# Token tower with convolution, spiking attention and top-two expert routing

A Trainium2 kernel in raw Bass, and a series of changes to it. Each change is traced through the code, then its result is given.

The kernel processes 16 sequences of 128 tokens in four groups of four. `front` sorts the stages of all groups by a start time plus a period per group, and every engine issues its own stages in that one order, with semaphores that count groups ordering reads and writes of the eight PSUM banks. Normalised rows are scattered from `stage` into the DRAM buffer `slots` by expert, and `rows_out` counts those scatters. The tile loop then loads 128 rows at a time into one of 16 `xt` buffers, runs the expert's two matmuls and scatters the results into `parts`. Finally the two expert results of each token are loaded back, weighted, added to `h0` and stored.

## The inputs

The reference program's inputs, by name, type and shape:

~~~text
x: int32 [16, 128]
mask_BS_f1_0: float32 [16, 128]
fside_BS_emb: float32 [16, 128]
L0_tok_pos: float32 [128, 128]
L0_tok_g1: float32 [128]
L0_tok_b1: float32 [128]
L0_tok_conv_w: float32 [3, 128, 256]
L0_tok_conv_b: float32 [256]
L0_tok_g2: float32 [128]
L0_tok_b2: float32 [128]
L0_attn_Wq: float32 [128, 128]
L0_attn_Wk: float32 [128, 128]
L0_attn_Wv: float32 [128, 128]
L0_ffn_Wr: float32 [128, 16]
L0_ffn_br: float32 [16]
L0_ffn_W1: float32 [16, 128, 256]
L0_ffn_b1: float32 [16, 256]
L0_ffn_W2: float32 [16, 256, 128]
L0_ffn_b2: float32 [16, 128]
~~~

## The kernel

This version passes the check below. Parts that the changes do not touch are left out, as marked.

~~~python
from contextlib import ExitStack
import concourse.bass as bass
from concourse import mybir
F32 = mybir.dt.float32
BF16 = mybir.dt.bfloat16
I32 = mybir.dt.int32
U32 = mybir.dt.uint32
ALU = mybir.AluOpType
ACT = mybir.ActivationFunctionType
AX_X = mybir.AxisListType.X
P = 128
LN_EPS = 1e-5
Q_THRESH = K_THRESH = 0.25
V_THRESH = 0.3
MASK_THRESH = 0.1
TOPK_FLOOR = 1e-9
TOPK = 2
RSQRT_SEED = float(0x5F3759DF)
ROW = 132
ROW_PLACE = 128
def tower_kernel(nc, x, emb, pos, g1, b1, conv_w, conv_b, g2, b2, Wq, Wk, Wv, Wr, br, W1, fb1, W2, fb2, out):
    SEQS, L = x.shape
    ROWS_EMB, D = emb.shape
    TAPS = conv_w.shape[0]
    EXPERTS, _, HID = W1.shape
    assert L == P and D == P and HID == 2 * P
    T = SEQS * L
    GS = 4
    GROUPS = SEQS // GS
    N = GS * L
    PAD = TAPS - 1
    REGION = T + P
    DUMMY = EXPERTS * REGION
    SLOTS = DUMMY + P
    FULL = TOPK * T // P
    TILES = FULL + EXPERTS
    U = 16
    assert TILES % U == 0
    NOWHERE = 1 << 20
    slots = nc.dram_tensor("slots", [SLOTS, ROW], F32).ap()
    parts = nc.dram_tensor("parts", [TOPK * T, D], F32).ap()
    with ExitStack() as ctx:
        def sb(name, shape, dt=F32):
            return ctx.enter_context(nc.sbuf_tensor(name, shape, dt))
        def sem(name):
            return ctx.enter_context(nc.semaphore(name))
        bank = [ctx.enter_context(nc.psum_tensor(f"bank{i}", [P, 512], F32)) for i in range(8)]
# ... lines 48 to 89 left out
        LNS = 4
# ... lines 91 to 128 left out
        act_hT = sb("act_hT", [P, 2, HID])
        y_sb = work_a[:].rearrange("p g (s d) -> p (g s) d", d=D)
        ids_in, emb_in, rows_in, conv_in, qkv_in = map(sem, ("ids_in", "emb_in", "rows_in", "conv_in", "qkv_in"))
        gb2_in, router_in, w1_in, w2_in, fb_in = map(sem, ("gb2_in", "router_in", "w1_in", "w2_in", "fb_in"))
        consts_ready = sem("consts_ready")
        pool_chain, dve_chain = sem("pool_chain"), sem("dve_chain")
        ids_ready, ids_spread, onehot_ready = map(sem, ("ids_ready", "ids_spread", "onehot_ready"))
        cols_psum, cols_ready, qkvT_psum, qkvT_ready = map(sem, ("cols_psum", "cols_ready", "qkvT_psum", "qkvT_ready"))
        x0_psum, x0_used = sem("x0_psum"), sem("x0_used")
        stats_ready = [sem(f"stats{i}_ready") for i in range(LNS)]
        ln_ready = [sem(f"ln{i}_ready") for i in range(LNS)]
        normed = [sem(f"normed{i}") for i in range(LNS)]
        xhatT_psum, x1T_ready, convg_psum, conva_psum = map(sem, ("xhatT_psum", "x1T_ready", "convg_psum", "conva_psum"))
        tanh_ready, a_ready, glu_ready, z_psum, scaled_ready, h0_ready = map(
            sem, ("tanh_ready", "a_ready", "glu_ready", "z_psum", "scaled_ready", "h0_ready"))
        xaT_psum, xaT_ready, qkv_psum, spikes_ready = map(sem, ("xaT_psum", "xaT_ready", "qkv_psum", "spikes_ready"))
        score_psum, routed_ready, attn_psum, h1_ready = map(sem, ("score_psum", "routed_ready", "attn_psum", "h1_ready"))
        xfT_psum, xfT_ready, logits_psum = map(sem, ("xfT_psum", "xfT_ready", "logits_psum"))
        logits_ready, shifted_ready, exp_ready, chosen_ready, rank_psum, slots_ready = map(
            sem, ("logits_ready", "shifted_ready", "exp_ready", "chosen_ready", "rank_psum", "slots_ready"))
        count_psum, count_ready, table_ready = map(sem, ("count_psum", "count_ready", "table_ready"))
        staged = sem("staged")
        rows_out, zeros_out, dummy_out = map(sem, ("rows_out", "zeros_out", "dummy_out"))
        xt_in = [sem(f"xt_in{i}") for i in range(U)]
        placed = [sem(f"placed{i}") for i in range(U)]
        t_xT_psum, t_xT, t_h_psum, t_h, t_act, t_actT_psum, t_actT, t_y_psum, t_y = map(
            sem, ("t_xT_psum", "t_xT", "t_h_psum", "t_h", "t_act", "t_actT_psum", "t_actT", "t_y_psum", "t_y"))
        parts_in = [sem(f"parts_in{g}") for g in range(GROUPS)]
        base_ready, stored = sem("base_ready"), sem("stored")
        scaled_y, y_out = [sem(f"scaled_y{g}") for g in range(GROUPS)], [sem(f"y_out{g}") for g in range(GROUPS)]
        def blocks(ap, s):
            return ap[:, s * P:(s + 1) * P]
        def by_seq(ap, n=P):
            return ap.rearrange("p (s n) -> p s n", n=n)
        EARLY = dict(x0=-2, weights=4, stats0=1, rsqrt0=3, ln0=5, xhatT=7, x1T=8, convg=9, conva=13, tanh=10, a=18)
        STAGES = dict(x1=13.5, glu=15, z=16, stats1=17, rsqrt1=17.1, ln1=19, scale=20, h0=20.5, stats2=21, rsqrt2=21.1, ln2=23, xaT=27, xaTout=27.2, qkv=28, spikes=29, score=31, mask=32, attn=33.5, h1out=33.7, stats3=34, rsqrt3=34.1, ln3=38, copy=43, xfT=38.5, xfTout=39, logits=39.5, logitsout=39.7, choose=41, rank=47, slot=49, scatter=53)
        EARLY_PERIOD, PERIOD = 13, 16
        def front(**program):
            order = [(start + EARLY_PERIOD * g, g, stage) for stage, start in EARLY.items() for g in range(GROUPS)]
            order += [(start + PERIOD * g, g, stage) for stage, start in STAGES.items() for g in range(GROUPS)]
            for _, g, stage in sorted(order):
                if stage in program:
                    program[stage](g)
        def norm_at(which, g):
            return slice(which * GROUPS + g, which * GROUPS + g + 1)
        def rsqrt(dve, link, at):
# ... lines 175 to 204 left out
        TILE_STEPS = dict(load_expert=0, turn_x=0, evacuate_x=0, first=1, add_b1=1, gelu=2, turn_act=3,
                          evacuate_act=3, second=4, add_b2=4)
        def experts(**program):
            for step in range(TILES + max(TILE_STEPS.values())):
                for name, run in program.items():
                    if 0 <= step - TILE_STEPS[name] < TILES:
                        run(step - TILE_STEPS[name])
        def experts_of(eng):
            of = {}
            def load_expert(j):
                if j < FULL:
                    e = eng.value_load(tile_w[0:1, j:j + 1], min_val=0, max_val=EXPERTS - 1)
                    of[j] = bass.ds(e, 1)
                else:
                    of[j] = slice(j - FULL, j - FULL + 1)
            return load_expert, of.__getitem__
        def flat(ap):
            return ap.rearrange("p o n -> p (o n)")
        work = dict(xhat=work_b, tanh=work_c, a=work_d, glu=work_a, zhat=work_b, scaled=work_c, xa=work_a, xaT=work_b, xfT=work_d)
        def zero_fill(eng, e):
            n = eng.value_load(count_i[0:1, e:e + 1], min_val=0, max_val=T)
            eng.dma_start(slots[bass.ds(n + e * REGION, P), :], zero_rows[:]).then_inc(zeros_out, 16)
        block = ctx.enter_context(nc.Block())
        @block.sync
        def _(sp):
            sp.dma_start(ids_i[:], x).then_inc(ids_in, 16)
            sp.dma_start(emb_sb[:], emb).then_inc(emb_in, 16)
            sp.dma_start(pos_sb[:], pos).then_inc(emb_in, 16)
            for i, row in enumerate((g1, b1, conv_b[0:D], conv_b[D:2 * D])):
                sp.dma_start(rows4[i:i + 1, :], row.rearrange("(o n) -> o n", o=1)).then_inc(rows_in, 16)
            sp.dma_start(convw_sb[:], conv_w.rearrange("w i o -> i w o")).then_inc(conv_in, 16)
            for i, w in enumerate((Wq, Wk, Wv)):
                sp.dma_start(wqkv[:, i, :], w).then_inc(qkv_in, 16)
            sp.dma_start(g2_bc[:], g2.partition_broadcast(P)).then_inc(gb2_in, 16)
            sp.dma_start(b2_bc[:], b2.partition_broadcast(P)).then_inc(gb2_in, 16)
            sp.dma_start(wr_sb[:], Wr).then_inc(router_in, 16)
            sp.dma_start(br_row[:], br.rearrange("(o n) -> o n", o=1)).then_inc(router_in, 16)
            sp.dma_start(w1_sb[:], W1.rearrange("e d h -> d e h")).then_inc(w1_in, 16)
            sp.dma_start(w2_sb[:], W2.rearrange("e (c p) d -> p e c d", p=P)).then_inc(w2_in, 16)
            sp.dma_start(fb1_bc[:].rearrange("p e h -> p (e h)"),
                         fb1.rearrange("e h -> (e h)").partition_broadcast(P)).then_inc(fb_in, 16)
            sp.dma_start(fb2_bc[:].rearrange("p e d -> p (e d)"),
                         fb2.rearrange("e d -> (e d)").partition_broadcast(P)).then_inc(fb_in, 16)
            sp.wait_ge(consts_ready, 2)
            sp.dma_start(slots[DUMMY:DUMMY + P, :], zero_rows[:]).then_inc(dummy_out, 16)
            sp.wait_ge(count_ready, 1)
            for e in range(EXPERTS // 2):
                zero_fill(sp, e)
            sp.wait_ge(table_ready, 1)
            sp.wait_ge(dummy_out, 16)
            sp.wait_ge(rows_out, 16 * TOPK * SEQS)
            for j in range(TILES):
                u = j % U
                if j < FULL:
                    row = sp.value_load(tile_row[0:1, j:j + 1], min_val=0, max_val=DUMMY)
                else:
                    row = sp.value_load(tail_row[0:1, j - FULL:j - FULL + 1], min_val=0, max_val=DUMMY - P)
                if j == FULL:
                    sp.wait_ge(zeros_out, 16 * EXPERTS)
                if j >= U:
                    sp.wait_ge(placed[u], 16 * (j // U))
                sp.dma_start(xt[:, u, :], slots[bass.ds(row, P), :]).then_inc(xt_in[u], 16)
            for u in range(U):
                sp.wait_ge(placed[u], 16 * (TILES // U))
            both = parts.rearrange("(k b p) d -> k p b d", k=TOPK, p=P)
            for g in range(GROUPS):
                for k, buf in enumerate((work_a, work_b)):
                    sp.dma_start(by_seq(buf[:, g, :]), both[k, :, g * GS:(g + 1) * GS, :]).then_inc(parts_in[g], 16)
            tokens = out.rearrange("b t d -> t b d")
            for g in range(GROUPS):
                sp.wait_ge(y_out[g], 1)
                sp.dma_start(tokens[:, g * GS:(g + 1) * GS, :],
                             by_seq((work_c, work_b)[g % 2][:, g, :])).then_inc(stored, 16)
            sp.wait_ge(stored, 16 * GROUPS)
        @block.gpsimd
        def _(pool):
            done = [0]
            def link(ins):
                done[0] += 1
                ins.then_inc(pool_chain, 1)
                pool.wait_ge(pool_chain, done[0])
            link(pool.memset(ident[:], 0.0))
            pool.iota(part_id[:], pattern=[[0, 1]], base=0, channel_multiplier=1, allow_small_or_imprecise_dtypes=True)
            link(pool.affine_select(out=ident[:], in_=ident[:], compare_op=ALU.not_equal, fill=1.0, base=0,
                                    pattern=[[-1, P]], channel_multiplier=1))
            pool.tensor_copy(ident_b[:], ident[:]).then_inc(consts_ready, 1)
            pool.memset(x1T[:, :, :, 0:PAD], 0.0)
            pool.memset(ones_b[:], 1.0)
            pool.memset(ones_row[:], 1.0)
            pool.memset(zero_rows[:], 0.0)
            pool.memset(zeros_e[:], 0.0)
            pool.memset(causal[:], 1.0)
            pool.memset(stage[:, :, :, :, D:], 0.0)
            link(pool.memset(chosen_sum[:, 0, :], 0.0))
            pool.affine_select(out=causal[:], in_=causal[:], compare_op=ALU.is_ge, fill=0.0, base=0,
# ... lines 300 to 302 left out
            pool.iota(expert_id[:], pattern=[[1, EXPERTS]], base=0, channel_multiplier=0,
                      allow_small_or_imprecise_dtypes=True)
            pool.iota(region_at[:], pattern=[[REGION, EXPERTS]], base=0, channel_multiplier=0,
                      allow_small_or_imprecise_dtypes=True)
# ... lines 307 to 313 left out
            def rsqrt_x0(g):
                if g >= 1:
                    pool.wait_ge(stats_ready[0], g + 1)
                    rsqrt_pool(pool, link, norm_at(0, g)).then_inc(ln_ready[0], 1)
            def scale_g2(g):
                if g == 0:
                    pool.wait_ge(gb2_in, 32)
                pool.wait_ge(normed[1], g + 1)
                pool.tensor_tensor(by_seq(work["scaled"][:, g, :]), by_seq(work["zhat"][:, g, :]),
                                   g2_bc[:].unsqueeze(1).broadcast_to([P, GS, D]), ALU.mult).then_inc(scaled_ready, 1)
            def scatter_rows(g):
                pool.wait_ge(staged, g + 1)
                pool.wait_ge(slots_ready, g + 1)
                for s in range(GS):
                    for k in range(TOPK):
                        pool.indirect_dma_start(
                            out=slots, out_offset=bass.IndirectOffsetOnAxis(
                                ap=slot_of[:, g, k, s:s + 1].bitcast(U32), axis=0),
                            in_=stage[:, k, g, s, :], in_offset=None).then_inc(rows_out, 16)
            front(rsqrt0=rsqrt_x0, scale=scale_g2, scatter=scatter_rows)
            last_place = pool.to_reg(TOPK * T - 1)
            for j in range(TILES):
                u = j % U
                pool.wait_ge(t_y, j + 1)
                pool.indirect_dma_start(
                    out=parts, out_offset=bass.IndirectOffsetOnAxis(ap=xt[:, u, ROW_PLACE:ROW_PLACE + 1].bitcast(U32), axis=0),
                    in_=y_sb[:, u, :], in_offset=None, bounds_check=last_place,
                    oob_is_err=False).then_inc(placed[u], 16)
            pool.wait_ge(base_ready, 1)
            for g in range(1, GROUPS, 2):
                pool.wait_ge(scaled_y[g], 1)
                link(pool.tensor_tensor(work_a[:, g, :], work_d[:, g, :], h0[:, g, :], ALU.add))
                pool.tensor_tensor(work_b[:, g, :], work_a[:, g, :], work_c[:, g, :], ALU.add).then_inc(y_out[g], 1)
        @block.scalar
        def _(act):
            def weights(g):
                if g == 0:
                    act.wait_ge(cols_psum, 1)
                    act.activation(cols4[:, 0:2], bank[7][:, 0:2], ACT.Copy)
                    act.activation(cols4[:, 2:4], bank[7][:, 2:4], ACT.Copy, scale=0.5).then_inc(cols_ready, 1)
                    act.wait_ge(qkvT_psum, 1)
                    act.activation(wqkvT[:].rearrange("p w n -> p (w n)"), bank[6][:, 0:3 * D],
                                   ACT.Copy).then_inc(qkvT_ready, 1)
                    act.wait_ge(cols_ready, 1)
            def normalise(g, which, src, dst):
                act.wait_ge(ln_ready[which], g + 1)
                at = which * GROUPS + g
                for s in range(GS):
                    last = act.activation(dst[s], src[s], ACT.Identity, scale=rs_work[:, 8, at, s:s + 1],
                                          bias=rs_work[:, 9, at, s:s + 1])
                last.then_inc(normed[which], 1)
            def parts_of(buf, g):
                return [blocks(buf[:, g, :], s) for s in range(GS)]
            def norm_x0(g):
                normalise(g, 0, [blocks(bank[0], s) for s in range(GS)], parts_of(work["xhat"], g))
            def evacuate_x1T(g):
                act.wait_ge(xhatT_psum, g + 1)
                act.activation(x1T[:, g, :, PAD:], by_seq(bank[0][:]), ACT.Identity, scale=cols4[:, 0:1],
                               bias=cols4[:, 1:2]).then_inc(x1T_ready, 1)
            def gate_tanh(g):
                act.wait_ge(convg_psum, g + 1)
                act.activation(work["tanh"][:, g, :], bank[2][:], ACT.Tanh, scale=0.5,
                               bias=cols4[:, 3:4]).then_inc(tanh_ready, 1)
            def gate_a(g):
                act.wait_ge(conva_psum, g + 1)
                act.activation(work["a"][:, g, :], bank[3][:], ACT.Identity, scale=0.5,
                               bias=cols4[:, 2:3]).then_inc(a_ready, 1)
            def norm_z(g):
                normalise(g, 1, [blocks(bank[1], s) for s in range(GS)], parts_of(work["zhat"], g))
            def norm_h0(g):
                normalise(g, 2, parts_of(h0, g), parts_of(work["xa"], g))
            def evacuate_xaT(g):
                act.wait_ge(xaT_psum, g + 1)
                act.activation(work["xaT"][:, g, :], bank[1][:], ACT.Copy).then_inc(xaT_ready, 1)
            def evacuate_h1(g):
                act.wait_ge(attn_psum, g + 1)
                act.activation(h1[:, g, :], bank[4][:], ACT.Copy).then_inc(h1_ready, 1)
            def norm_h1(g):
                normalise(g, 3, parts_of(h1, g), [stage[:, 0, g, s, 0:D] for s in range(GS)])
            def copy_rows(g):
                act.wait_ge(normed[3], g + 1)
                act.activation(stage[:, 1, g, :, 0:D], stage[:, 0, g, :, 0:D], ACT.Copy).then_inc(staged, 1)
            def evacuate_xfT(g):
                act.wait_ge(xfT_psum, g + 1)
                act.activation(work["xfT"][:, g, :], bank[6][:], ACT.Copy).then_inc(xfT_ready, 1)
            def copy_logits(g):
                act.wait_ge(logits_psum, g + 1)
                act.activation(logits[:, g * GS:(g + 1) * GS, :].rearrange("p s e -> p (s e)"),
                               bank[7][:, 0:GS * EXPERTS], ACT.Copy).then_inc(logits_ready, 1)
            front(weights=weights, ln0=norm_x0, x1T=evacuate_x1T, tanh=gate_tanh, a=gate_a, logitsout=copy_logits, ln1=norm_z, ln2=norm_h0, xaTout=evacuate_xaT, h1out=evacuate_h1, ln3=norm_h1,
                  copy=copy_rows, xfTout=evacuate_xfT)
            act.wait_ge(shifted_ready, 1)
            act.activation(exps[:], shifted[:], ACT.Exp)
            act.activation(top_exps[:], top_shifted[:], ACT.Exp).then_inc(exp_ready, 1)
# ... lines 408 to 410 left out
            def evacuate_x(j):
                b = j % 2
                act.wait_ge(t_xT_psum, j + 1)
                act.activation(xtT[:, b, :], bank[b][:, 0:P], ACT.Copy).then_inc(t_xT, 1)
            def gelu(j):
                b = j % 2
                act.wait_ge(t_h, j + 1)
                act.activation(act_h[:, b, :], hid[:, b, :], ACT.Gelu).then_inc(t_act, 1)
            def evacuate_act(j):
                b = j % 2
                act.wait_ge(t_actT_psum, j + 1)
                act.activation(act_hT[:, b, :], bank[4 + b][:, 0:HID], ACT.Copy).then_inc(t_actT, 1)
            experts(evacuate_x=evacuate_x, evacuate_act=evacuate_act, gelu=gelu)
            act.wait_ge(base_ready, 1)
            for g in range(1, GROUPS, 2):
                act.wait_ge(parts_in[g], 32)
                for s in range(GS):
                    act.activation(blocks(work_d[:, g, :], s), blocks(work_a[:, g, :], s), ACT.Identity,
                                   scale=w_top[:, g * GS + s, 0:1])
                    last = act.activation(blocks(work_c[:, g, :], s), blocks(work_b[:, g, :], s), ACT.Identity,
                                          scale=w_top[:, g * GS + s, 1:2])
                last.then_inc(scaled_y[g], 1)
        @block.vector
        def _(dve):
            done = [0]
            def link(ins):
                done[0] += 1
                ins.then_inc(dve_chain, 1)
                dve.wait_ge(dve_chain, done[0])
            dve.wait_ge(ids_in, 16)
            link(dve.tensor_scalar(ids_f[:, 0, :], ids_i[:], 0.0, float(ROWS_EMB), ALU.is_lt, ALU.mult))
# ... lines 442 to 449 left out
            def layer_stats(g, which, src):
                for s in range(GS):
                    last = dve.bn_stats(stats[:, which, g, s, :], blocks(src, s))
                link(last)
                for s in range(GS):
                    last = dve.bn_aggr(mean_var[:, which * GROUPS + g, s, :], stats[:, which, g, s, :])
                last.then_inc(stats_ready[which], 1)
            def scale_and_shift(which, g):
                dve.wait_ge(stats_ready[which], g + 1)
                rsqrt(dve, link, norm_at(which, g)).then_inc(ln_ready[which], 1)
            def stats_x0(g):
                if g == 1:
                    dve.wait_ge(consts_ready, 2)
                dve.wait_ge(x0_psum, g + 1)
                layer_stats(g, 0, bank[0])
            def rsqrt_x0(g):
                if g == 0:
                    scale_and_shift(0, g)
            def glu(g):
                dve.wait_ge(tanh_ready, g + 1)
                dve.wait_ge(a_ready, g + 1)
                dve.scalar_tensor_tensor(out=work["glu"][:, g, :], in0=work["tanh"][:, g, :], scalar=1.0,
                                         in1=work["a"][:, g, :], op0=ALU.add, op1=ALU.mult).then_inc(glu_ready, 1)
            def stats_z(g):
                dve.wait_ge(z_psum, g + 1)
                layer_stats(g, 1, bank[1])
            def rsqrt_z(g):
                scale_and_shift(1, g)
            def make_h0(g):
                dve.wait_ge(scaled_ready, g + 1)
                dve.tensor_tensor(by_seq(h0[:, g, :]), by_seq(work["scaled"][:, g, :]),
                                  b2_bc[:].unsqueeze(1).broadcast_to([P, GS, D]), ALU.add).then_inc(h0_ready, 1)
            def stats_h0(g):
                dve.wait_ge(h0_ready, g + 1)
                layer_stats(g, 2, h0[:, g, :])
            def rsqrt_h0(g):
                scale_and_shift(2, g)
            def spikes(g):
                dve.wait_ge(qkv_psum, g + 1)
                dve.tensor_scalar(spike_q[:, g, :], bank[4][:], Q_THRESH, None, ALU.is_ge)
                dve.tensor_scalar(spike_k[:, g, :], bank[5][:], K_THRESH, None, ALU.is_ge)
                dve.tensor_scalar(spike_v[:, g, :], bank[6][:], V_THRESH, None, ALU.is_ge).then_inc(spikes_ready, 1)
            def route_mask(g):
                dve.wait_ge(score_psum, g + 1)
                dve.scalar_tensor_tensor(out=by_seq(routed[:, g, :]), in0=by_seq(bank[5][:]), scalar=MASK_THRESH,
                                         in1=causal[:].unsqueeze(1).broadcast_to([P, GS, P]), op0=ALU.is_gt,
                                         op1=ALU.mult).then_inc(routed_ready, 1)
            def stats_h1(g):
                dve.wait_ge(h1_ready, g + 1)
                layer_stats(g, 3, h1[:, g, :])
            def rsqrt_h1(g):
                scale_and_shift(3, g)
            def by_expert(ap):
                return ap.rearrange("p (s e) -> p s e", e=EXPERTS)
# ... lines 504 to 524 left out
            def slots_of(g):
                dve.wait_ge(rank_psum, g + 1)
                link(dve.tensor_tensor(rank_of[:, g, :, :], chosen[:, g, :, :],
                                       bank[7][:, 64:64 + GS * EXPERTS].unsqueeze(1)
                                       .broadcast_to([P, TOPK, GS * EXPERTS]), ALU.mult))
                link(dve.tensor_reduce(slot_f[:, g, :], rank_of[:, g, :, :].rearrange("p k (s e) -> p (k s) e", e=EXPERTS),
                                       AX_X, ALU.add))
                dve.tensor_copy(slot_of[:, g, :, :].rearrange("p k s -> p (k s)"),
                                slot_f[:, g, :]).then_inc(slots_ready, 1)
# ... lines 534 to 565 left out
            link(dve.tensor_tensor(top_probs[:], top_exps[:],
                                   w_work[:, 1, :].unsqueeze(2).broadcast_to([P, GROUPS * GS, TOPK]), ALU.mult))
            link(dve.tensor_tensor(w_work[:, 2, :], top_probs[:, :, 0], top_probs[:, :, 1], ALU.add))
            link(dve.tensor_scalar(w_work[:, 3, :], w_work[:, 2, :], TOPK_FLOOR, None, ALU.max))
            link(dve.reciprocal(w_work[:, 4, :], w_work[:, 3, :]))
            dve.tensor_tensor(w_top[:], top_probs[:],
                                   w_work[:, 4, :].unsqueeze(2).broadcast_to([P, GROUPS * GS, TOPK]),
                                   ALU.mult).then_inc(base_ready, 1)
            dve.wait_ge(table_ready, 1)
            dve.wait_ge(fb_in, 32)
            load_expert, expert_of = experts_of(dve)
            def add_b1(j):
                b = j % 2
                dve.wait_ge(t_h_psum, j + 1)
                dve.tensor_tensor(hid[:, b, :], bank[2 + b][:, 0:HID], flat(fb1_bc[:, expert_of(j), :]),
                                  ALU.add).then_inc(t_h, 1)
            def add_b2(j):
                u, b = j % U, j % 2
                dve.wait_ge(t_y_psum, j + 1)
                dve.tensor_tensor(y_sb[:, u, :], bank[6 + b][:, 0:D], flat(fb2_bc[:, expert_of(j), :]),
                                  ALU.add).then_inc(t_y, 1)
            experts(load_expert=load_expert, add_b2=add_b2, add_b1=add_b1)
            dve.wait_ge(base_ready, 1)
            for g in range(0, GROUPS, 2):
                dve.wait_ge(parts_in[g], 32)
                for s in range(GS):
                    last = dve.scalar_tensor_tensor(
                        out=blocks(work_d[:, g, :], s), in0=blocks(work_a[:, g, :], s), scalar=w_top[:, g * GS + s, 0:1],
                        in1=blocks(h0[:, g, :], s), op0=ALU.mult, op1=ALU.add)
                link(last)
                for s in range(GS):
                    last = dve.scalar_tensor_tensor(
                        out=blocks(work_c[:, g, :], s), in0=blocks(work_b[:, g, :], s), scalar=w_top[:, g * GS + s, 1:2],
                        in1=blocks(work_d[:, g, :], s), op0=ALU.mult, op1=ALU.add)
                last.then_inc(y_out[g], 1)
        @block.tensor
        def _(pe):
            pe.wait_ge(consts_ready, 1)
            pe.wait_ge(ids_ready, 1)
            for g in range(GROUPS):
                for s in range(GS):
                    b = g * GS + s
                    last = pe.matmul(blocks(bank[2 + g][0:ROWS_EMB, :], s),
                                     ident_b[0:SEQS, b:b + 1].broadcast_to([SEQS, ROWS_EMB]), ids_b[:],
                                     start=True, stop=True)
                last.then_inc(ids_spread, 1)
            def weights(g):
                if g == 0:
                    pe.wait_ge(onehot_ready, GROUPS)
                    pe.wait_ge(rows_in, 64)
                    pe.transpose(bank[7][:, 0:4], rows4[:], ident[0:4, 0:4]).then_inc(cols_psum, 1)
                    pe.wait_ge(qkv_in, 48)
                    for i in range(3):
                        last = pe.transpose(bank[6][:, i * D:(i + 1) * D], wqkv[:, i, :], ident[:])
                    last.then_inc(qkvT_psum, 1)
                    pe.wait_ge(consts_ready, 2)
            def turn(dst, src):
                for s in range(GS):
                    last = pe.transpose(blocks(dst, s), src[s], ident[:])
                return last
            def parts_of(buf, g):
                return [blocks(buf[:, g, :], s) for s in range(GS)]
            def lookup(g):
                if g == 0:
                    pe.wait_ge(emb_in, 32)
                if g >= 1:
                    pe.wait_ge(x1T_ready, g)
                pe.matmul(by_seq(bank[0][:]), ident[:], pos_sb[:].unsqueeze(1).broadcast_to([P, GS, D]),
                          start=True, stop=False)
                pe.wait_ge(onehot_ready, g + 1)
                for s in range(GS):
                    last = pe.matmul(blocks(bank[0], s), blocks(onehot[:, g, :], s), emb_sb[:], start=False,
                                     stop=(s == GS - 1))
                last.then_inc(x0_psum, 1)
            def turn_xhat(g):
                pe.wait_ge(normed[0], g + 1)
                turn(bank[0], parts_of(work["xhat"], g)).then_inc(xhatT_psum, 1)
            def conv(half, g, free, full):
                if g == 0:
                    pe.wait_ge(conv_in, 16)
                pe.wait_ge(x1T_ready, g + 1)
                if g >= 1:
                    pe.wait_ge(free, g)
                acc = bank[3 - half]
                for w in range(TAPS):
                    last = pe.matmul(by_seq(acc[:]), convw_sb[:, w, half * D:(half + 1) * D],
                                     x1T[:, g, :, w:w + L], start=(w == 0), stop=(w == TAPS - 1))
                last.then_inc(full, 1)
            def conv_gate(g):
                conv(1, g, tanh_ready, convg_psum)
            def conv_a(g):
                conv(0, g, a_ready, conva_psum)
            def add_x1(g):
                pe.wait_ge(x1T_ready, g + 1)
                if g >= 1:
                    pe.wait_ge(xaT_ready, g)
                for s in range(GS):
                    pe.matmul(blocks(bank[1], s), x1T[:, g, s, PAD:], ident[:], start=(s == 0), stop=False)
            def add_glu(g):
                pe.wait_ge(glu_ready, g + 1)
                for s in range(GS):
                    last = pe.matmul(blocks(bank[1], s), blocks(work["glu"][:, g, :], s), ident[:], start=False,
                                     stop=(s == GS - 1))
                last.then_inc(z_psum, 1)
            def turn_xa(g):
                pe.wait_ge(normed[2], g + 1)
                turn(bank[1], parts_of(work["xa"], g)).then_inc(xaT_psum, 1)
            def project(g):
                if g == 0:
                    pe.wait_ge(qkvT_ready, 1)
                pe.wait_ge(xaT_ready, g + 1)
                if g >= 1:
                    pe.wait_ge(h1_ready, g)
                    pe.wait_ge(xfT_ready, g)
                xaT = work["xaT"][:, g, :]
                pe.matmul(bank[4][:], wqkvT[:, 0, :], xaT, start=True, stop=True)
                pe.matmul(bank[5][:], wqkvT[:, 1, :], xaT, start=True, stop=True)
                for s in range(GS):
                    last = pe.matmul(blocks(bank[6], s), blocks(xaT, s), wqkvT[:, 2, :], start=True, stop=True)
                last.then_inc(qkv_psum, 1)
            def score(g):
                pe.wait_ge(spikes_ready, g + 1)
                for s in range(GS):
                    last = pe.matmul(blocks(bank[5], s), blocks(spike_k[:, g, :], s), blocks(spike_q[:, g, :], s),
                                     start=True, stop=True)
                last.then_inc(score_psum, 1)
                pe.matmul(bank[4][:], ident[:], h0[:, g, :], start=True, stop=False)
            def attend(g):
                pe.wait_ge(routed_ready, g + 1)
                for s in range(GS):
                    last = pe.matmul(blocks(bank[4], s), blocks(routed[:, g, :], s), blocks(spike_v[:, g, :], s),
                                     start=False, stop=(s == GS - 1))
                last.then_inc(attn_psum, 1)
            def turn_xf(g):
                pe.wait_ge(normed[3], g + 1)
                turn(bank[6], [stage[:, 0, g, s, 0:D] for s in range(GS)]).then_inc(xfT_psum, 1)
            def router(g):
                if g == 0:
                    pe.wait_ge(router_in, 32)
                pe.wait_ge(xfT_ready, g + 1)
                if g >= 1:
                    pe.wait_ge(slots_ready, g)
                pe.matmul(bank[7][:, 0:GS * EXPERTS].rearrange("p (s e) -> p s e", e=EXPERTS), ones_row[:],
                          br_row[:].unsqueeze(1).broadcast_to([1, GS, EXPERTS]), start=True, stop=False)
                for s in range(GS):
                    last = pe.matmul(bank[7][:, s * EXPERTS:(s + 1) * EXPERTS], blocks(work["xfT"][:, g, :], s),
                                     wr_sb[:], start=False, stop=(s == GS - 1))
                last.then_inc(logits_psum, 1)
            def rank(g):
                pe.wait_ge(chosen_ready, 2 * g + 1)
                ranks = bank[7][:, 64:64 + GS * EXPERTS]
                pe.matmul(ranks.rearrange("p (s e) -> p s e", e=EXPERTS), ones_row[:],
                          region_at[0:1, :].unsqueeze(1).broadcast_to([1, GS, EXPERTS]), start=True, stop=False)
                pe.matmul(ranks, before_b[:], chosen_b[:, g, :], start=False, stop=False)
                for s in range(GS - 1):
                    behind = GS - 1 - s
                    pe.matmul(ranks[:, (s + 1) * EXPERTS:].rearrange("p (s e) -> p s e", e=EXPERTS), ones_b[:],
                              chosen_b[:, g, s * EXPERTS:(s + 1) * EXPERTS].unsqueeze(1)
                              .broadcast_to([P, behind, EXPERTS]), start=False, stop=False)
                pe.matmul(ranks.rearrange("p (s e) -> p s e", e=EXPERTS), ones_b[:],
                          chosen_sum[:, g, :].unsqueeze(1).broadcast_to([P, GS, EXPERTS]),
                          start=False, stop=True).then_inc(rank_psum, 1)
                if g == GROUPS - 1:
                    pe.wait_ge(slots_ready, GROUPS)
                    pe.matmul(bank[7][:, 128:128 + EXPERTS], ones_b[:], chosen_sum[:, GROUPS, :],
                              start=True, stop=True).then_inc(count_psum, 1)
            front(weights=weights, x0=lookup, xhatT=turn_xhat, convg=conv_gate, conva=conv_a, x1=add_x1, z=add_glu, xaT=turn_xa, qkv=project, score=score, attn=attend,
                  xfT=turn_xf, logits=router, rank=rank)
# ... lines 734 to 737 left out
            def turn_x(j):
                u, b = j % U, j % 2
                pe.wait_ge(xt_in[u], 16 * (j // U + 1))
                pe.transpose(bank[b][:, 0:P], xt[:, u, 0:D], ident[:]).then_inc(t_xT_psum, 1)
            def first(j):
                b = j % 2
                pe.wait_ge(t_xT, j + 1)
                pe.matmul(bank[2 + b][:, 0:HID], xtT[:, b, :], flat(w1_sb[:, expert_of(j), :]),
                          start=True, stop=True).then_inc(t_h_psum, 1)
            def turn_act(j):
                b = j % 2
                pe.wait_ge(t_act, j + 1)
                for c in range(2):
                    last = pe.transpose(bank[4 + b][:, c * P:(c + 1) * P], act_h[:, b, c * P:(c + 1) * P], ident[:])
                last.then_inc(t_actT_psum, 1)
            def second(j):
                b = j % 2
                pe.wait_ge(t_actT, j + 1)
                if j == TILES - 1:
                    pe.wait_ge(t_y, j - 1)
                for c in range(2):
                    last = pe.matmul(bank[6 + b][:, 0:D], act_hT[:, b, c * P:(c + 1) * P],
                                     flat(w2_sb[:, expert_of(j), c, :]), start=(c == 0), stop=(c == 1))
                last.then_inc(t_y_psum, 1)
            experts(load_expert=load_expert, turn_x=turn_x, turn_act=turn_act, second=second, first=first)
_INS = ["x", "fside_BS_emb", "L0_tok_pos", "L0_tok_g1", "L0_tok_b1", "L0_tok_conv_w", "L0_tok_conv_b", "L0_tok_g2",
        "L0_tok_b2", "L0_attn_Wq", "L0_attn_Wk", "L0_attn_Wv", "L0_ffn_Wr", "L0_ffn_br", "L0_ffn_W1", "L0_ffn_b1",
        "L0_ffn_W2", "L0_ffn_b2"]
def kernel(**inputs):
# ... lines 767 to 772 left out
    for name in _INS:
        a = _np.ascontiguousarray(inputs[name])
        arrays[f"in_{name}_dram"] = a
        args.append(nc.dram_tensor(f"in_{name}_dram", a.shape, _mybir.dt.from_np(a.dtype), kind="ExternalInput").ap())
    args.append(nc.dram_tensor("out_0_dram", (16, 128, 128), _mybir.dt.float32, kind="ExternalOutput").ap())
# ... lines 778 to 781 left out
~~~

## The check

Each version is built for the chip and then run in the instruction-level simulator with its race detector on. The run must end, and the outputs must be finite and agree with the reference within bounds. A version can fail by a data race (a PSUM bank conflict among them), a semaphore race, a deadlock, NaN or inf, wrong values, a read of memory that it has not written, or a refusal by the build. The simulator fills memory that was never written with NaN and refuses most reads of bytes that still belong to an earlier tile.

## Change 1, to the kernel above

~~~diff
--- before.py
+++ after.py
@@ -154,8 +154,7 @@
         t_xT_psum, t_xT, t_h_psum, t_h, t_act, t_actT_psum, t_actT, t_y_psum, t_y = map(
             sem, ("t_xT_psum", "t_xT", "t_h_psum", "t_h", "t_act", "t_actT_psum", "t_actT", "t_y_psum", "t_y"))
         parts_in = [sem(f"parts_in{g}") for g in range(GROUPS)]
-        base_ready, stored = sem("base_ready"), sem("stored")
-        scaled_y, y_out = [sem(f"scaled_y{g}") for g in range(GROUPS)], [sem(f"y_out{g}") for g in range(GROUPS)]
+        base_ready, stored, scaled_y, y_out = map(sem, ("base_ready", "stored", "scaled_y", "y_out"))
         def blocks(ap, s):
             return ap[:, s * P:(s + 1) * P]
         def by_seq(ap, n=P):
@@ -252,13 +251,14 @@
                 zero_fill(sp, e)
             sp.wait_ge(table_ready, 1)
             sp.wait_ge(dummy_out, 16)
-            sp.wait_ge(rows_out, 16 * TOPK * SEQS)
             for j in range(TILES):
                 u = j % U
                 if j < FULL:
                     row = sp.value_load(tile_row[0:1, j:j + 1], min_val=0, max_val=DUMMY)
                 else:
                     row = sp.value_load(tail_row[0:1, j - FULL:j - FULL + 1], min_val=0, max_val=DUMMY - P)
+                if j == 0:
+                    sp.wait_ge(rows_out, 16 * TOPK * SEQS)
                 if j == FULL:
                     sp.wait_ge(zeros_out, 16 * EXPERTS)
                 if j >= U:
@@ -272,9 +272,9 @@
                     sp.dma_start(by_seq(buf[:, g, :]), both[k, :, g * GS:(g + 1) * GS, :]).then_inc(parts_in[g], 16)
             tokens = out.rearrange("b t d -> t b d")
             for g in range(GROUPS):
-                sp.wait_ge(y_out[g], 1)
+                sp.wait_ge(y_out, g + 1)
                 sp.dma_start(tokens[:, g * GS:(g + 1) * GS, :],
-                             by_seq((work_c, work_b)[g % 2][:, g, :])).then_inc(stored, 16)
+                             by_seq(work_a[:, g, :])).then_inc(stored, 16)
             sp.wait_ge(stored, 16 * GROUPS)
         @block.gpsimd
         def _(pool):
@@ -339,11 +339,6 @@
                     out=parts, out_offset=bass.IndirectOffsetOnAxis(ap=xt[:, u, ROW_PLACE:ROW_PLACE + 1].bitcast(U32), axis=0),
                     in_=y_sb[:, u, :], in_offset=None, bounds_check=last_place,
                     oob_is_err=False).then_inc(placed[u], 16)
-            pool.wait_ge(base_ready, 1)
-            for g in range(1, GROUPS, 2):
-                pool.wait_ge(scaled_y[g], 1)
-                link(pool.tensor_tensor(work_a[:, g, :], work_d[:, g, :], h0[:, g, :], ALU.add))
-                pool.tensor_tensor(work_b[:, g, :], work_a[:, g, :], work_c[:, g, :], ALU.add).then_inc(y_out[g], 1)
         @block.scalar
         def _(act):
             def weights(g):
@@ -422,14 +417,12 @@
                 act.activation(act_hT[:, b, :], bank[4 + b][:, 0:HID], ACT.Copy).then_inc(t_actT, 1)
             experts(evacuate_x=evacuate_x, evacuate_act=evacuate_act, gelu=gelu)
             act.wait_ge(base_ready, 1)
-            for g in range(1, GROUPS, 2):
+            for g in range(GROUPS):
                 act.wait_ge(parts_in[g], 32)
                 for s in range(GS):
-                    act.activation(blocks(work_d[:, g, :], s), blocks(work_a[:, g, :], s), ACT.Identity,
-                                   scale=w_top[:, g * GS + s, 0:1])
                     last = act.activation(blocks(work_c[:, g, :], s), blocks(work_b[:, g, :], s), ACT.Identity,
                                           scale=w_top[:, g * GS + s, 1:2])
-                last.then_inc(scaled_y[g], 1)
+                last.then_inc(scaled_y, 1)
         @block.vector
         def _(dve):
             done = [0]
@@ -586,18 +579,15 @@
                                   ALU.add).then_inc(t_y, 1)
             experts(load_expert=load_expert, add_b2=add_b2, add_b1=add_b1)
             dve.wait_ge(base_ready, 1)
-            for g in range(0, GROUPS, 2):
+            for g in range(GROUPS):
                 dve.wait_ge(parts_in[g], 32)
                 for s in range(GS):
                     last = dve.scalar_tensor_tensor(
                         out=blocks(work_d[:, g, :], s), in0=blocks(work_a[:, g, :], s), scalar=w_top[:, g * GS + s, 0:1],
                         in1=blocks(h0[:, g, :], s), op0=ALU.mult, op1=ALU.add)
                 link(last)
-                for s in range(GS):
-                    last = dve.scalar_tensor_tensor(
-                        out=blocks(work_c[:, g, :], s), in0=blocks(work_b[:, g, :], s), scalar=w_top[:, g * GS + s, 1:2],
-                        in1=blocks(work_d[:, g, :], s), op0=ALU.mult, op1=ALU.add)
-                last.then_inc(y_out[g], 1)
+                dve.wait_ge(scaled_y, g + 1)
+                dve.tensor_tensor(work_a[:, g, :], work_d[:, g, :], work_c[:, g, :], ALU.add).then_inc(y_out, 1)
         @block.tensor
         def _(pe):
             pe.wait_ge(consts_ready, 1)
@@ -658,7 +648,7 @@
             def add_x1(g):
                 pe.wait_ge(x1T_ready, g + 1)
                 if g >= 1:
-                    pe.wait_ge(xaT_ready, g)
+                    pe.wait_ge(normed[1], g)
                 for s in range(GS):
                     pe.matmul(blocks(bank[1], s), x1T[:, g, s, PAD:], ident[:], start=(s == 0), stop=False)
             def add_glu(g):
~~~

The final combination becomes one loop over all groups, with `act` scaling into `work_c`, `dve` writing sums to `work_a`, and counting `scaled_y` and `y_out`; the `rows_out` wait moves and `add_x1` waits on `normed[1]`. Two things are to be checked: whether `add_x1` writes `bank[1]` only after `evacuate_xaT` has read it, and whether each `work_a` slice is stored only after its final sum.

`turn_xa` and `add_x1` both write `bank[1]`, and `evacuate_xaT` reads the transposes from it. In the order that `front` sorts, group g-1 has `xaT` at 11 + 16g and `qkv` at 12 + 16g, and group g has `x1` at 13.5 + 16g. All three run on the tensor engine. `project(g-1)` waits for `xaT_ready` to reach g, the count that `evacuate_xaT(g-1)` raises, so the engine has passed that count before it issues `add_x1(g)`. The older readers, `stats_z` and `norm_z`, lie before `normed[1]` reaches g. Every read of the bank is finished.

`parts_in[g]` reaches 32 from two loads, one into `work_a` and one into `work_b`. `dve` forms `work_d` from `work_a` and waits for it through `link(last)`. `act` forms `work_c` and raises `scaled_y` once per group, in group order. The `tensor_tensor` into `work_a[:, g, :]` follows both, and its increment is number g + 1 of `y_out`, which `sp` awaits. The `rows_out` wait at `j == 0` still precedes the first load from `slots`. Each slice is stored after its sum.

Verdict: it passes the check.

Result: the version passed the check.

## Change 2, to the kernel above

~~~diff
--- before.py
+++ after.py
@@ -160,9 +160,9 @@
             return ap[:, s * P:(s + 1) * P]
         def by_seq(ap, n=P):
             return ap.rearrange("p (s n) -> p s n", n=n)
-        EARLY = dict(x0=-2, weights=4, stats0=1, rsqrt0=3, ln0=5, xhatT=7, x1T=8, convg=9, conva=13, tanh=10, a=18)
+        EARLY = dict(x0=0, weights=0.5, stats0=1, rsqrt0=2, ln0=3, xhatT=4, x1T=5, convg=7, conva=9, tanh=8, a=12)
         STAGES = dict(x1=13.5, glu=15, z=16, stats1=17, rsqrt1=17.1, ln1=19, scale=20, h0=20.5, stats2=21, rsqrt2=21.1, ln2=23, xaT=27, xaTout=27.2, qkv=28, spikes=29, score=31, mask=32, attn=33.5, h1out=33.7, stats3=34, rsqrt3=34.1, ln3=38, copy=43, xfT=38.5, xfTout=39, logits=39.5, logitsout=39.7, choose=41, rank=47, slot=49, scatter=53)
-        EARLY_PERIOD, PERIOD = 13, 16
+        EARLY_PERIOD, PERIOD = 6, 16
         def front(**program):
             order = [(start + EARLY_PERIOD * g, g, stage) for stage, start in EARLY.items() for g in range(GROUPS)]
             order += [(start + PERIOD * g, g, stage) for stage, start in STAGES.items() for g in range(GROUPS)]
@@ -384,7 +384,7 @@
                 normalise(g, 2, parts_of(h0, g), parts_of(work["xa"], g))
             def evacuate_xaT(g):
                 act.wait_ge(xaT_psum, g + 1)
-                act.activation(work["xaT"][:, g, :], bank[1][:], ACT.Copy).then_inc(xaT_ready, 1)
+                act.activation(work["xaT"][:, g, :], bank[0][:], ACT.Copy).then_inc(xaT_ready, 1)
             def evacuate_h1(g):
                 act.wait_ge(attn_psum, g + 1)
                 act.activation(h1[:, g, :], bank[4][:], ACT.Copy).then_inc(h1_ready, 1)
@@ -395,7 +395,7 @@
                 act.activation(stage[:, 1, g, :, 0:D], stage[:, 0, g, :, 0:D], ACT.Copy).then_inc(staged, 1)
             def evacuate_xfT(g):
                 act.wait_ge(xfT_psum, g + 1)
-                act.activation(work["xfT"][:, g, :], bank[6][:], ACT.Copy).then_inc(xfT_ready, 1)
+                act.activation(work["xfT"][:, g, :], bank[3][:], ACT.Copy).then_inc(xfT_ready, 1)
             def copy_logits(g):
                 act.wait_ge(logits_psum, g + 1)
                 act.activation(logits[:, g * GS:(g + 1) * GS, :].rearrange("p s e -> p (s e)"),
@@ -658,7 +658,7 @@
             def add_x1(g):
                 pe.wait_ge(x1T_ready, g + 1)
                 if g >= 1:
-                    pe.wait_ge(xaT_ready, g)
+                    pe.wait_ge(normed[1], g)
                 for s in range(GS):
                     pe.matmul(blocks(bank[1], s), x1T[:, g, s, PAD:], ident[:], start=(s == 0), stop=False)
             def add_glu(g):
@@ -669,14 +669,17 @@
                 last.then_inc(z_psum, 1)
             def turn_xa(g):
                 pe.wait_ge(normed[2], g + 1)
-                turn(bank[1], parts_of(work["xa"], g)).then_inc(xaT_psum, 1)
+                if g == 0:
+                    pe.wait_ge(x1T_ready, GROUPS)
+                else:
+                    pe.wait_ge(xaT_ready, g)
+                turn(bank[0], parts_of(work["xa"], g)).then_inc(xaT_psum, 1)
             def project(g):
                 if g == 0:
                     pe.wait_ge(qkvT_ready, 1)
                 pe.wait_ge(xaT_ready, g + 1)
                 if g >= 1:
                     pe.wait_ge(h1_ready, g)
-                    pe.wait_ge(xfT_ready, g)
                 xaT = work["xaT"][:, g, :]
                 pe.matmul(bank[4][:], wqkvT[:, 0, :], xaT, start=True, stop=True)
                 pe.matmul(bank[5][:], wqkvT[:, 1, :], xaT, start=True, stop=True)
@@ -698,7 +701,11 @@
                 last.then_inc(attn_psum, 1)
             def turn_xf(g):
                 pe.wait_ge(normed[3], g + 1)
-                turn(bank[6], [stage[:, 0, g, s, 0:D] for s in range(GS)]).then_inc(xfT_psum, 1)
+                if g == 0:
+                    pe.wait_ge(a_ready, GROUPS)
+                else:
+                    pe.wait_ge(xfT_ready, g)
+                turn(bank[3], [stage[:, 0, g, s, 0:D] for s in range(GS)]).then_inc(xfT_psum, 1)
             def router(g):
                 if g == 0:
                     pe.wait_ge(router_in, 32)
~~~

The `xa` transposes move to `bank[0]` and the `xf` transposes to `bank[3]`, the waits follow, and the `EARLY` stages are packed at a period of 6. Two things are to be checked: whether `turn_xa` and `turn_xf` write `bank[0]` and `bank[3]` only after every earlier reader has finished, and whether the new `EARLY` order lets every engine's waits be met without a cycle.

`bank[0]` is read by `stats_x0`, `norm_x0` and `evacuate_x1T`, and the last of these raises `x1T_ready`. `turn_xa(0)` waits for all 4 counts, and a later `turn_xa(g)` waits for `xaT_ready` at g, raised by the read of `evacuate_xaT(g-1)`. `bank[3]` is read by `gate_a`. `turn_xf(0)` waits for 4 counts of `a_ready`, later ones for `xfT_ready`. In `project(g)`, `h1_ready` at g lies behind `spikes(g-1)`, the reader of `bank[6]`. Both moved transposes follow every earlier reader.

All engines issue in one sorted order, so a cycle needs a wait whose producer sorts later. `x0` at 6g waits on the previous group's `x1T` at 6g - 1. `convg` at 6g + 7 waits on `tanh` at 6g + 2, and `conva` at 6g + 9 on `a` at 6g + 6. `x1` at 16g + 13.5 waits on `x1T` at 6g + 5 and `ln1` at 16g + 3. `glu` at 16g + 15 waits on `a` at 6g + 12. `xaT` at 27 waits on `x1T` of group 3 at 23, and `xfT` at 38.5 on `a` of group 3 at 30. No wait closes a cycle.

Verdict: it passes the check.

Result: the version passed the check.

## Change 3, on top of change 1

~~~diff
--- before.py
+++ after.py
@@ -159,9 +159,9 @@
             return ap[:, s * P:(s + 1) * P]
         def by_seq(ap, n=P):
             return ap.rearrange("p (s n) -> p s n", n=n)
-        EARLY = dict(x0=-2, weights=4, stats0=1, rsqrt0=3, ln0=5, xhatT=7, x1T=8, convg=9, conva=13, tanh=10, a=18)
+        EARLY = dict(x0=0, weights=0.5, stats0=1, rsqrt0=2, ln0=3, xhatT=4, x1T=5, convg=7, conva=9, tanh=8, a=12)
         STAGES = dict(x1=13.5, glu=15, z=16, stats1=17, rsqrt1=17.1, ln1=19, scale=20, h0=20.5, stats2=21, rsqrt2=21.1, ln2=23, xaT=27, xaTout=27.2, qkv=28, spikes=29, score=31, mask=32, attn=33.5, h1out=33.7, stats3=34, rsqrt3=34.1, ln3=38, copy=43, xfT=38.5, xfTout=39, logits=39.5, logitsout=39.7, choose=41, rank=47, slot=49, scatter=53)
-        EARLY_PERIOD, PERIOD = 13, 16
+        EARLY_PERIOD, PERIOD = 6, 16
         def front(**program):
             order = [(start + EARLY_PERIOD * g, g, stage) for stage, start in EARLY.items() for g in range(GROUPS)]
             order += [(start + PERIOD * g, g, stage) for stage, start in STAGES.items() for g in range(GROUPS)]
@@ -251,6 +251,7 @@
                 zero_fill(sp, e)
             sp.wait_ge(table_ready, 1)
             sp.wait_ge(dummy_out, 16)
+            sp.wait_ge(rows_out, 16 * TOPK * SEQS)
             for j in range(TILES):
                 u = j % U
                 if j < FULL:
@@ -591,6 +592,14 @@
         @block.tensor
         def _(pe):
             pe.wait_ge(consts_ready, 1)
+            def begin_x0(g):
+                if g == 0:
+                    pe.wait_ge(emb_in, 32)
+                else:
+                    pe.wait_ge(x1T_ready, g)
+                pe.matmul(by_seq(bank[0][:]), ident[:], pos_sb[:].unsqueeze(1).broadcast_to([P, GS, D]),
+                          start=True, stop=False)
+            begin_x0(0)
             pe.wait_ge(ids_ready, 1)
             for g in range(GROUPS):
                 for s in range(GS):
@@ -616,12 +625,8 @@
             def parts_of(buf, g):
                 return [blocks(buf[:, g, :], s) for s in range(GS)]
             def lookup(g):
-                if g == 0:
-                    pe.wait_ge(emb_in, 32)
                 if g >= 1:
-                    pe.wait_ge(x1T_ready, g)
-                pe.matmul(by_seq(bank[0][:]), ident[:], pos_sb[:].unsqueeze(1).broadcast_to([P, GS, D]),
-                          start=True, stop=False)
+                    begin_x0(g)
                 pe.wait_ge(onehot_ready, g + 1)
                 for s in range(GS):
                     last = pe.matmul(blocks(bank[0], s), blocks(onehot[:, g, :], s), emb_sb[:], start=False,
@@ -648,7 +653,7 @@
             def add_x1(g):
                 pe.wait_ge(x1T_ready, g + 1)
                 if g >= 1:
-                    pe.wait_ge(normed[1], g)
+                    pe.wait_ge(xaT_ready, g)
                 for s in range(GS):
                     pe.matmul(blocks(bank[1], s), x1T[:, g, s, PAD:], ident[:], start=(s == 0), stop=False)
             def add_glu(g):
~~~

The position matmul moves into `begin_x0`, issued for group 0 before the `ids_ready` wait; `EARLY` is packed at a period of 6, `add_x1` waits on `xaT_ready`, and a `rows_out` wait precedes the tile loop. Two things are to be checked: whether `bank[0]` keeps the partial sum until `lookup` completes it, and whether the new stage order lets every wait be met.

`begin_x0(0)` writes `bank[0]` with `start=True, stop=False`, after `consts_ready` has covered `ident` and `emb_in` at 32 has covered both `emb_sb` and `pos_sb`. The tensor engine next issues the id-spreading matmuls into `bank[2 + g]`, which are banks 2 to 5. The Trainium skill, "PSUM — Partial Sum Buffer", states that a starting matmul clears accumulation bits only in its own 2 KiB bank. Stage `x0` of group 0 sorts first at 0, so `lookup(0)` adds to `bank[0]` before `weights` at 0.5. For later groups, `begin_x0(g)` runs inside `lookup(g)` directly before the embedding matmuls. The partial sum survives.

Every engine follows the sorted order. `x0` at 6g waits on `x1T` of the previous group at 6g - 1. `convg` at 6g + 7 waits on `tanh` at 6g + 2, and `conva` at 6g + 9 on `a` at 6g + 6. `glu` at 16g + 15 waits on `a` at 6g + 12. `x1` at 16g + 13.5 waits on `xaTout` at 16g + 11.2. The `rows_out` count of 512 equals 32 scatters of 16. Each producer sorts before its waiter, so every wait is met.

Verdict: it passes the check.

Result: the version passed the check.

## Change 4, to the kernel above

~~~diff
--- before.py
+++ after.py
@@ -601,6 +601,14 @@
         @block.tensor
         def _(pe):
             pe.wait_ge(consts_ready, 1)
+            def begin_x0(g):
+                if g == 0:
+                    pe.wait_ge(emb_in, 32)
+                else:
+                    pe.wait_ge(x1T_ready, g)
+                pe.matmul(by_seq(bank[0][:]), ident[:], pos_sb[:].unsqueeze(1).broadcast_to([P, GS, D]),
+                          start=True, stop=False)
+            begin_x0(0)
             pe.wait_ge(ids_ready, 1)
             for g in range(GROUPS):
                 for s in range(GS):
@@ -626,12 +634,8 @@
             def parts_of(buf, g):
                 return [blocks(buf[:, g, :], s) for s in range(GS)]
             def lookup(g):
-                if g == 0:
-                    pe.wait_ge(emb_in, 32)
                 if g >= 1:
-                    pe.wait_ge(x1T_ready, g)
-                pe.matmul(by_seq(bank[0][:]), ident[:], pos_sb[:].unsqueeze(1).broadcast_to([P, GS, D]),
-                          start=True, stop=False)
+                    begin_x0(g)
                 pe.wait_ge(onehot_ready, g + 1)
                 for s in range(GS):
                     last = pe.matmul(blocks(bank[0], s), blocks(onehot[:, g, :], s), emb_sb[:], start=False,
~~~

The position matmul of `lookup` moves into `begin_x0`, which for group 0 is issued before the `ids_ready` wait and the id-spreading matmuls. Two things are to be checked: whether `ident` and `pos_sb` are complete when `begin_x0(0)` reads them, and whether the accumulation opened in `bank[0]` is undisturbed until `lookup(0)` adds the embedding rows.

`ident` is built on `pool` by a `memset` and an `affine_select`, each passed through `link`, and the `tensor_copy` into `ident_b` that reads it raises `consts_ready`. The tensor engine waits for that count of 1 before `begin_x0(0)`. Inside, `pe.wait_ge(emb_in, 32)` needs both 16-count loads, `emb_sb` and `pos_sb`. `sp` issues these two at the head of its program, before any wait, so the new position of the wait depends on nothing later. Both operands are complete when the matmul reads them.

The matmul opens its sum over the 512 columns of `bank[0]`. The id-spreading matmuls that follow write `bank[2 + g]` for g of 0 to 3, banks 2 to 5. The Trainium skill, "PSUM — Partial Sum Buffer", limits the clearing done by a starting matmul to the bank it writes, so the bits of `bank[0]` stay set. `x0` of group 0 sorts first at -2, ahead of `weights` at 4. `lookup(0)` then waits for `onehot_ready` and adds four blocks with `start=False`, and only the last raises `x0_psum`, which `stats_x0` awaits. The sum is completed undisturbed.

Verdict: it passes the check.

Result: the version passed the check.
